# Moving the V transposes of later groups from TensorE to DMA transposes of 16-bit planes

A Trainium2 kernel in raw Bass, reviewed for correctness before it was run.

## The reference

~~~python
import numpy as np
import jax
import jax.numpy as jnp
def _softmax(x, axis=-1):
    return jax.nn.softmax(x, axis=axis)
def _gelu(x):
    return jax.nn.gelu(x, approximate=True)
def _silu(x):
    return jax.nn.silu(x)
def _sigmoid(x):
    return jax.nn.sigmoid(x)
def _layernorm(x, axis=-1, eps=1e-05):
    m = jnp.mean(x, axis=axis, keepdims=True)
    v = jnp.var(x, axis=axis, keepdims=True)
    return (x - m) / jnp.sqrt(v + eps)
def _scatter_add(tgt, idx, src, axis=0):
    return tgt.at[idx].add(src)
def _segment_sum(src, seg, n):
    return jax.ops.segment_sum(src, seg, n)
kernel_name = 'mk_pixart_resid_d1_seqx_r4_c5c29e'
def setup_inputs(seed: int=0):
    np.random.seed(seed)
    _w = jnp.asarray
    def _rec_inputs():
        import jax
        import jax.numpy as jnp
        _rk = jax.random.key(seed)
        x = -0.0002928 + 1 * jax.random.normal(jax.random.fold_in(_rk, 1), (8, 256, 512), jnp.float32)
        _lenS = 256 - jax.random.randint(jax.random.fold_in(_rk, 7), (8,), 0, max(1, 256 // 4) + 1, jnp.int32)
        _lenS2 = 256 - jax.random.randint(jax.random.fold_in(_rk, 8), (8,), 0, max(1, 256 // 4) + 1, jnp.int32)
        _ctx_2048P = jax.random.normal(jax.random.fold_in(_rk, 11), (8, 16, 512), jnp.float32)
        _ctx_2048c = jax.random.dirichlet(jax.random.fold_in(_rk, 511), 0.3 * jnp.ones((16,), jnp.float32), (8, 256))
        _ctx_2048t = jnp.einsum('bsk,bkd->bsd', _ctx_2048c, _ctx_2048P)
        _ctx_2048t = _ctx_2048t * jax.lax.rsqrt(jnp.mean(jnp.square(_ctx_2048t)) + 1e-12) * 0.953939
        ctx_2048 = -1.39393e-06 + 0.999914 * (_ctx_2048t + 0.3 * jax.random.normal(jax.random.fold_in(_rk, 611), (8, 256, 512), jnp.float32))
        itok_B_779_1933 = jax.random.randint(jax.random.fold_in(_rk, 12), (8,), 779, 1934, jnp.int32)
        return (x, ctx_2048, itok_B_779_1933)
    x, ctx_2048, itok_B_779_1933 = _rec_inputs()
    def _L0_xcond_setup():
        import jax, jax.numpy as jnp
        import numpy as np
        NUM_HEADS = 8
        HEAD_DIM = 64
        AVG_K_LENGTH = 20
        SCALE = 1.0 / (HEAD_DIM ** 0.5 * float(np.log(AVG_K_LENGTH)))
        key = jax.random.key(seed)
        k1, k2, k3, k4 = jax.random.split(key, 4)
        B, HD, LQ, LK = (4, NUM_HEADS * HEAD_DIM, 512, 512)
        q = jax.random.normal(k1, (B, HD, LQ), dtype=jnp.float32)
        k = jax.random.normal(k2, (B, HD, LK), dtype=jnp.float32)
        v = jax.random.normal(k3, (B, HD, LK), dtype=jnp.float32)
        k_length = jax.random.randint(k4, (B,), 128, LK + 1, dtype=jnp.int32)
        return {'q': q, 'k': k, 'v': v, 'k_length': k_length}
    _L0_xcond_all = _L0_xcond_setup()
    _L0_xcond_in = {k: v for k, v in _L0_xcond_all.items() if k in ()}
    del _L0_xcond_all
    def _L0_ffn_setup():
        import jax, jax.numpy as jnp
        import numpy as np
        from jax import lax
        DIM = 512
        E = 8
        K = 2
        RANK = 32
        CAP_FACTOR = 1.25
        def gelu(x):
            return jax.nn.gelu(x, approximate=False)
        def _moe_forward(x, gate_w, w1, b1, w2, b2, wd, wu, sw1, sb1, sw2, sb2, swd, swu):
            B, S, D = x.shape
            T = B * S
            cap = max(1, int(T * CAP_FACTOR / E))
            xt = x.reshape(T, D)
            logits = xt @ gate_w
            probs_full = jax.nn.softmax(logits, axis=-1)
            top_p, top_i = lax.top_k(probs_full, K)
            out = jnp.zeros_like(xt)
            for k in range(K):
                e = top_i[:, k]
                w = top_p[:, k]
                onehot = jax.nn.one_hot(e, E, dtype=jnp.int32)
                pos_all = jnp.cumsum(onehot, axis=0) - 1
                pos = jnp.take_along_axis(pos_all, e[:, None], axis=1)[:, 0]
                keep = pos < cap
                pos_c = jnp.where(keep, pos, cap)
                buf = jnp.zeros((E, cap, D), x.dtype).at[e, pos_c].set(xt * keep[:, None].astype(x.dtype), mode='drop')
                h = gelu(jnp.einsum('ecd,edf->ecf', buf, w1) + b1[:, None, :])
                y = jnp.einsum('ecf,efd->ecd', h, w2) + b2[:, None, :]
                a = jnp.einsum('ecr,erd->ecd', gelu(jnp.einsum('ecd,edr->ecr', buf, wd)), wu)
                y = y + a
                tok = y[e, jnp.minimum(pos_c, cap - 1)]
                out = out + tok * keep[:, None].astype(x.dtype) * w[:, None]
            sh = gelu(xt @ sw1 + sb1) @ sw2 + sb2
            sh = sh + gelu(xt @ swd) @ swu
            out = out + 0.2 * sh
            return out.reshape(B, S, D)
        key = jax.random.key(seed)
        ks = jax.random.split(key, 16)
        s = 0.02
        d, h = (DIM, 4 * DIM)
        inp = {'x': jax.random.normal(ks[0], (4, 512, d), dtype=jnp.float32), 'gate_w': jax.random.normal(ks[1], (d, E), dtype=jnp.float32) * s, 'w1': jax.random.normal(ks[2], (E, d, h), dtype=jnp.float32) * s, 'b1': jnp.zeros((E, h), dtype=jnp.float32), 'w2': jax.random.normal(ks[3], (E, h, d), dtype=jnp.float32) * s, 'b2': jnp.zeros((E, d), dtype=jnp.float32), 'wd': jax.random.normal(ks[4], (E, d, RANK), dtype=jnp.float32) * s, 'wu': jax.random.normal(ks[5], (E, RANK, d), dtype=jnp.float32) * s, 'sw1': jax.random.normal(ks[6], (d, h), dtype=jnp.float32) * s, 'sb1': jnp.zeros((h,), dtype=jnp.float32), 'sw2': jax.random.normal(ks[7], (h, d), dtype=jnp.float32) * s, 'sb2': jnp.zeros((d,), dtype=jnp.float32), 'swd': jax.random.normal(ks[8], (d, RANK), dtype=jnp.float32) * s, 'swu': jax.random.normal(ks[9], (RANK, d), dtype=jnp.float32) * s}
        return inp
    _L0_ffn_all = _L0_ffn_setup()
    _L0_ffn_in = {k: v for k, v in _L0_ffn_all.items() if k in ('gate_w', 'w1', 'b1', 'w2', 'b2', 'wd', 'wu', 'sw1', 'sb1', 'sw2', 'sb2', 'swd', 'swu')}
    del _L0_ffn_all
    return {'x': x, 'ctx_2048': ctx_2048, 'itok_B_779_1933': itok_B_779_1933, 'L0_ffn_gate_w': _L0_ffn_in['gate_w'], 'L0_ffn_w1': _L0_ffn_in['w1'], 'L0_ffn_b1': _L0_ffn_in['b1'], 'L0_ffn_w2': _L0_ffn_in['w2'], 'L0_ffn_b2': _L0_ffn_in['b2'], 'L0_ffn_wd': _L0_ffn_in['wd'], 'L0_ffn_wu': _L0_ffn_in['wu'], 'L0_ffn_sw1': _L0_ffn_in['sw1'], 'L0_ffn_sb1': _L0_ffn_in['sb1'], 'L0_ffn_sw2': _L0_ffn_in['sw2'], 'L0_ffn_sb2': _L0_ffn_in['sb2'], 'L0_ffn_swd': _L0_ffn_in['swd'], 'L0_ffn_swu': _L0_ffn_in['swu']}
def reference(x, ctx_2048, itok_B_779_1933, L0_ffn_gate_w, L0_ffn_w1, L0_ffn_b1, L0_ffn_w2, L0_ffn_b2, L0_ffn_wd, L0_ffn_wu, L0_ffn_sw1, L0_ffn_sb1, L0_ffn_sw2, L0_ffn_sb2, L0_ffn_swd, L0_ffn_swu):
    import jax
    import jax.numpy as jnp
    def _L0_xcond_ref(q, k, v, k_length):
        import jax, jax.numpy as jnp
        import numpy as np
        NUM_HEADS = 8
        HEAD_DIM = 64
        AVG_K_LENGTH = 20
        SCALE = 1.0 / (HEAD_DIM ** 0.5 * float(np.log(AVG_K_LENGTH)))
        b, hd, lq = q.shape
        lk = k.shape[-1]
        d = hd // NUM_HEADS
        qh = q.reshape(b, NUM_HEADS, d, lq)
        kh = k.reshape(b, NUM_HEADS, d, lk)
        vh = v.reshape(b, NUM_HEADS, d, lk)
        s = SCALE * jnp.log(k_length.astype(jnp.float32))[:, None, None, None]
        attn = jnp.einsum('bhdq,bhdk->bhqk', qh, kh)
        attn = jax.nn.softmax(s * attn, axis=-1)
        out = jnp.einsum('bhqk,bhdk->bhdq', attn, vh)
        return out.reshape(b, hd, lq)
    def _L0_ffn_ref(x, gate_w, w1, b1, w2, b2, wd, wu, sw1, sb1, sw2, sb2, swd, swu):
        import jax, jax.numpy as jnp
        import numpy as np
        from jax import lax
        DIM = 512
        E = 8
        K = 2
        RANK = 32
        CAP_FACTOR = 1.25
        def gelu(x):
            return jax.nn.gelu(x, approximate=False)
        def _moe_forward(x, gate_w, w1, b1, w2, b2, wd, wu, sw1, sb1, sw2, sb2, swd, swu):
            B, S, D = x.shape
            T = B * S
            cap = max(1, int(T * CAP_FACTOR / E))
            xt = x.reshape(T, D)
            logits = xt @ gate_w
            probs_full = jax.nn.softmax(logits, axis=-1)
            top_p, top_i = lax.top_k(probs_full, K)
            out = jnp.zeros_like(xt)
            for k in range(K):
                e = top_i[:, k]
                w = top_p[:, k]
                onehot = jax.nn.one_hot(e, E, dtype=jnp.int32)
                pos_all = jnp.cumsum(onehot, axis=0) - 1
                pos = jnp.take_along_axis(pos_all, e[:, None], axis=1)[:, 0]
                keep = pos < cap
                pos_c = jnp.where(keep, pos, cap)
                buf = jnp.zeros((E, cap, D), x.dtype).at[e, pos_c].set(xt * keep[:, None].astype(x.dtype), mode='drop')
                h = gelu(jnp.einsum('ecd,edf->ecf', buf, w1) + b1[:, None, :])
                y = jnp.einsum('ecf,efd->ecd', h, w2) + b2[:, None, :]
                a = jnp.einsum('ecr,erd->ecd', gelu(jnp.einsum('ecd,edr->ecr', buf, wd)), wu)
                y = y + a
                tok = y[e, jnp.minimum(pos_c, cap - 1)]
                out = out + tok * keep[:, None].astype(x.dtype) * w[:, None]
            sh = gelu(xt @ sw1 + sb1) @ sw2 + sb2
            sh = sh + gelu(xt @ swd) @ swu
            out = out + 0.2 * sh
            return out.reshape(B, S, D)
        return _moe_forward(x, gate_w, w1, b1, w2, b2, wd, wu, sw1, sb1, sw2, sb2, swd, swu)
    x = x + _L0_xcond_ref(_layernorm(x, axis=-1), ctx_2048, ctx_2048, itok_B_779_1933)
    x = x + _L0_ffn_ref(_layernorm(x, axis=-1), L0_ffn_gate_w, L0_ffn_w1, L0_ffn_b1, L0_ffn_w2, L0_ffn_b2, L0_ffn_wd, L0_ffn_wu, L0_ffn_sw1, L0_ffn_sb1, L0_ffn_sw2, L0_ffn_sb2, L0_ffn_swd, L0_ffn_swu)
    return x
_drawn_inputs = setup_inputs
def setup_inputs(seed=0):
    import zlib
    import numpy as np
    out = dict(_drawn_inputs(seed))
    spreads = {'L0_ffn_b1': (0.0, 0.734),
     'L0_ffn_b2': (0.0, 0.387),
     'L0_ffn_sb1': (0.0, 0.8),
     'L0_ffn_sb2': (0.0, 0.545)}
    factors = {'L0_ffn_wd': 8.0, 'L0_ffn_wu': 8.0, 'L0_ffn_swd': 8.0, 'L0_ffn_swu': 8.0}
    for name, (base, spread) in spreads.items():
        noise = np.random.default_rng([zlib.crc32(name.encode()), seed]).standard_normal(out[name].shape)
        drawn = base * np.exp(spread * noise) if base else spread * noise
        out[name] = jnp.asarray(drawn.astype(out[name].dtype))
    for name, factor in factors.items():
        out[name] = (out[name] * factor).astype(out[name].dtype)
    return out
~~~

## The kernel before

This version passed the check below.

Parts that the change does not touch are left out, as marked.

~~~python
from contextlib import ExitStack
import concourse.bass as bass
from concourse import mybir
import itertools
import numpy as np
F32 = mybir.dt.float32
BF16 = mybir.dt.bfloat16
I32 = mybir.dt.int32
U16 = mybir.dt.uint16
ALU = mybir.AluOpType
ACT = mybir.ActivationFunctionType
X_AXIS = mybir.AxisListType.X
P = 128
B, C, L = 8, 256, 512
T, D = B * C, L
HEADS, HD = 8, 32
GROUPS = T // P
GH = P // HD
QT = L // P
UNITS = GH * QT
SCALE = 1.0 / (64 ** 0.5 * float(np.log(20)))
EPS = 1e-5
E, TOPK, RANK = 8, 2, 32
F = 4 * D
CAP = int(T * 1.25 / E)
SLOTS = TOPK * CAP
CH = SLOTS // P
KB, FB = D // P, F // P
PASS = 256
FIRST = [0, *range(1, GROUPS, PASS // P), GROUPS]
PASSES = len(FIRST) - 1
DROPPED = 1 << 14
STACK = 6
WIDE = RANK * 3
RANK_TILES = P // RANK
RANK_COLS = SLOTS // RANK_TILES
NX, NS = 4, 4
NPH = 8
NST = 3
WINDOWS = GROUPS // 2
SUMMED = [2, *range(4, GROUPS)]
EARLY = 8
LATE = 8
PREP = 3
AHEAD = 10
ONES = 3
PARTS = [0, 10, 14, GROUPS]
MOST = max(b - a for a, b in zip(PARTS, PARTS[1:]))
ROWS = T + SLOTS
TURNS = [(1, 2), (2, 2), (3, 12)]
# ... lines 51 to 57 left out
def work_order():
# ... lines 59 to 103 left out
    def max_rows(g):
        add("rows", g)
        for h in range(GH):
            yield
            add("row", g, h)
    def scores(first, last):
        for n in range(first, last):
            g, i = divmod(n, UNITS)
# ... lines 112 to 149 left out
    def exponentials_and_down(w):
        downs = [shared_down(w - 1, c) for c in range(len(groups_of(w - 1)))]
        last = w == WINDOWS - 1
        for k, g in enumerate((2 * w, 2 * w + 1)):
# ... lines 154 to 159 left out
                side = left_over[:]
                if not last:
                    side.append(prepare(g + 3, 2))
                score = scores((g + 1) * UNITS + UNITS - LATE, (g + 2) * UNITS)
            for i in range(UNITS):
                if g in SUMMED and i % 2 and i > GH:
                    sums.append((g * UNITS + i, (g, i // GH, i % GH // 2)))
                add("exp", g, i)
                if i >= (UNITS - EARLY if k else 2):
                    next(score, None)
                if k == 0:
                    if i == LATE + 2:
                        add("parts", g + 1)
                    elif i > LATE + 3:
                        next(rows, None)
                if last and k == 1 and i == 2:
                    add("first_stages")
                if i >= (ONES if k else 5):
                    one_of(side, 1 if k == 0 and i < LATE else 2)
                if not k or not last:
                    one_of(first_part)
                if last and (k or not side):
                    if early:
                        one_of(early, 4)
                    else:
                        one_of(placed)
                ready_sums(g * UNITS + i - 1)
                one_of(downs, 2 if k == 0 and i < 2 else 1)
                if i % GH == 2 and (i > GH or k == 1):
                    value_step(*divmod(g * QT + i // GH - 1, QT))
                    if i < GH and g - 1 in SUMMED:
# ... lines 191 to 195 left out
    def up_pass(w):
# ... lines 197 to 207 left out
            chain.append(rows2(a))
        left = [rows2(b)]
        if not more:
            chain += left
        ahead = prepare(a + 4) if a + 4 < GROUPS else iter(())
        for n, _ in enumerate(shared_up(w)):
            next(score, None)
            if n >= PREP:
                next(ahead, None)
            if n == 0:
                ready_sums(b * UNITS + UNITS)
            if n == ONES - 1:
                value_step(b, QT - 1)
                if b in SUMMED:
                    add("ones", b)
            if more and n in (2, 3):
                add("turn_v", a + n)
                if a + 4 < GROUPS and n == 3:
                    add("load", a + 4)
                    add("c_load", a + 4)
            if n >= UNITS - EARLY + 3:
                next(rows, None)
            if w == 0 and n == 13:
                add("wu", E)
            if n >= ONES - 1:
                one_of(chain, 1 if more and n < 9 else 2)
            if not more and n >= 9:
                one_of(placed, 2)
                if not chain:
                    one_of(routing, 6)
        one_of(chain, 99)
        for _ in ahead:
            pass
        left_over[:] = left if more else []
        if a + 5 < GROUPS:
# ... lines 243 to 442 left out
def build(nc, x, ctx_in, itok, gate_w, w1, b1, w2, b2, wd, wu, sw1, sb1, sw2, sb2, swd, swu, out):
    stack = ExitStack()
    with stack:
        def sb(name, shape, dt):
            return stack.enter_context(nc.sbuf_tensor(name, shape, dt))
        def sem(name):
            return stack.enter_context(nc.semaphore(name))
        mm, tr = nc.tensor.matmul, nc.tensor.transpose
        dv, ac, gp = nc.vector, nc.scalar, nc.gpsimd
        x_rows = x.rearrange("b c l -> (b c) l")
        ctx_rows = ctx_in.rearrange("b c l -> (b c) l")
        parts_dram = nc.dram_tensor("split_parts", [2, 4, P, L], BF16, kind="Internal").ap()
        xn_rows = nc.dram_tensor("normed_rows", [ROWS, 2 * D], BF16, kind="Internal").ap()
        table = nc.dram_tensor("slot_table", [E * SLOTS, 2], I32, kind="Internal").ap()
        w1h, w1l = sb("w1h", [P, KB, F], BF16), sb("w1l", [P, KB, F], BF16)
        w2h, w2l = sb("w2h", [P, FB, D], BF16), sb("w2l", [P, FB, D], BF16)
        wdf = sb("wdf", [P, KB, RANK], F32)
        wdh, wdl = sb("wdh", [P, KB, WIDE], BF16), sb("wdl", [P, KB, WIDE], BF16)
        wuf, wus = sb("wuf", [WIDE, D], F32), sb("wus", [P, D], BF16)
        hidden = sb("hidden", [P, 2 * FB * SLOTS], BF16)
        hh, hl = (hidden[:, k * FB * SLOTS:(k + 1) * FB * SLOTS].rearrange("p (f n) -> p f n", n=SLOTS) for k in range(2))
        hf = [sb(f"hf{i}", [P, SLOTS], F32) for i in range(2)]
        low = [sb(f"low{i}", [P, SLOTS], BF16) for i in range(2)]
        lowf = sb("lowf", [WIDE, SLOTS], F32)
        yout = [sb(f"yout{i}", [P, D], F32) for i in range(3)]
        ident = sb("ident", [P, P], F32)
        identb = sb("identb", [P, P], BF16)
        before = sb("before", [P, P], BF16)
        ones = sb("ones", [P, P], BF16)
        ones_f = sb("ones_f", [P, HD], F32)
        half, zero = sb("half", [P, 1], F32), sb("zero", [P, 1], F32)
        b1rows, b1cols = sb("b1rows", [P, P], F32), sb("b1cols", [P, E * FB], F32)
        sb1rows, sb1cols = sb("sb1rows", [FB, P], F32), sb("sb1cols", [P, FB], F32)
        b2f = sb("b2f", [E + 1, D], F32)
        b2parts = sb("b2parts", [E + 1, 3, D], BF16)
        gate = sb("gate", [P, KB, E], F32)
        logits = sb("logits", [P, GROUPS, E], F32)
        slots = sb("slots", [P, E, CH, 2], I32)
        counts, late_count = sb("counts", [1, TOPK * E], I32), sb("late_count", [1, 1], I32)
        base = nc.sbuf_base
        offset = [base + (-base) % 64]
        limit = nc.sbuf_usable_end
        def at(name, shape, dt, size):
            n = size
            for s in shape[1:]:
                n *= s
            t = nc.alloc_sbuf_tensor_at(name, shape, dt, offset=offset[0])
            offset[0] += n + (-n) % 64
            if offset[0] > limit:
# ... lines 492 to 502 left out
        QS, KS = zip(*[[at(f"{n}{i}", [P, GH, L], BF16, 2) for n in ("QS", "KS")] for i in range(NS)])
        VT = [at(f"VT{i}", [P, L], F32, 4) for i in range(2)]
# ... lines 505 to 514 left out
        MS = at("MS", [P, UNITS, HD], BF16, 2)
# ... lines 516 to 554 left out
        PB = stack.enter_context(nc.psum_tensor("banks", [P, 8, 512], F32))
        def bank(i):
            return PB[:, i, :]
        s_pool = sem("s_pool")
        s_dve = sem("s_dve")
        s_act = sem("s_act")
        s_fills = sem("s_fills")
        s_scale = sem("s_scale")
        s_b2 = sem("s_b2")
        s_bias, s_biasc = sem("s_bias"), sem("s_biasc")
        s_small = sem("s_small")
        s_x = [sem(f"s_xin{i}") for i in range(NX)]
        s_c = [sem(f"s_cin{i}") for i in range(2)]
        s_eps, s_rstd, s_eps2, s_rstd2 = (sem(n) for n in ("s_eps", "s_rstd", "s_eps2", "s_rstd2"))
        s_norm, s_xhi, s_xth = sem("s_norm"), sem("s_xhi"), sem("s_xth")
        s_xlo, s_clo, s_khi = sem("s_xlo"), sem("s_clo"), sem("s_khi")
        s_parts, s_first_parts = sem("s_parts"), [sem(f"s_first_parts{i}") for i in range(2)]
        s_stack = [sem(f"s_stack{i}") for i in range(NS)]
        s_vt, s_vtc = sem("s_vt"), sem("s_vtc")
        s_score, s_max, s_ms, s_rows, s_row = (sem(n) for n in ("s_score", "s_max", "s_ms", "s_rows", "s_row"))
        s_st, s_exp = sem("s_st"), sem("s_exp")
        s_sum, s_ones = sem("s_sum"), sem("s_ones")
        s_pv, s_den, s_attn, s_out = (sem(n) for n in ("s_pv", "s_den", "s_attn", "s_out"))
        s_x1st = [sem(f"s_x1st{i}") for i in range(NX)]
        s_x2, s_x2r = sem("s_x2"), sem("s_x2r")
        s_x2st = [sem(f"s_x2st{i}") for i in range(2)]
        s_x2t, s_x2tc, s_gate, s_logit, s_xt = (sem(n) for n in ("s_x2t", "s_x2tc", "s_gate", "s_logit", "s_xt"))
        s_rank, s_low, s_up, s_gelu, s_rgelu = (sem(n) for n in ("s_rank", "s_low", "s_up", "s_gelu", "s_rgelu"))
        s_hha, s_hl = sem("s_hha"), sem("s_hl")
        s_down, s_y = sem("s_down"), sem("s_y")
        s_yst = [sem(f"s_yst{i}") for i in range(3)]
        s_last = sem("s_last")
        s_hstage = [sem(f"s_hstage{i}") for i in range(8)]
        s_stage = [sem(f"s_stage{i}") for i in range(NST)]
# ... lines 589 to 599 left out
        CONSTANTS, FILLS = 9, NS + 3
# ... lines 601 to 665 left out
        def sync_program(sp):
            dma = nc.sync.dma_start
            def load_quarter(n):
                e, q = divmod(n, 8)
                src = (w1[e].rearrange("(k p) f -> p k f", p=P)[:, :, q * 512:q * 512 + 512] if q < 4
                       else w2[e].rearrange("(k p) d -> p k d", p=P)[:, (q - 4) * 4:(q - 4) * 4 + 4, :])
                dma(stage[n % NST][:, :].rearrange("p (a w) -> p a w", w=512), src).then_inc(s_stage[n % NST], 16)
            for unit in plan:
                kind = unit[0]
                if kind == "load":
                    g = unit[1]
                    rows = slice(P * g, P * g + P)
                    if g >= NX:
                        sp.wait_ge(s_x2, g - NX + 1)
                        sp.wait_ge(s_x1st[g % NX], 16 * (g // NX))
                    dma(xin[g % NX][:, :], x_rows[rows, :]).then_inc(s_x[g % NX], 16)
                elif kind == "c_load":
                    g = unit[1]
                    rows = slice(P * g, P * g + P)
                    if g >= 2:
                        sp.wait_ge(s_clo, g - 1)
                        sp.wait_ge(s_khi, g - 1)
                        sp.wait_ge(s_vt, g - 1)
                    dma(cin[g % 2][:, :], ctx_rows[rows, :]).then_inc(s_c[g % 2], 16)
                elif kind == "small":
                    dma(scale_i[:, :], itok.rearrange("(a b) -> a b", a=1).partition_broadcast(P).rearrange("p a b -> p (a b)")).then_inc(s_small, 16)
                    dma(gate[:, :, :], gate_w.rearrange("(k p) e -> p k e", p=P)).then_inc(s_small, 16)
                    dma(b1rows[:, :], b1.rearrange("e (c p) -> (e c) p", p=P)).then_inc(s_small, 16)
                    dma(sb1rows[:, :], sb1.rearrange("(c p) -> c p", p=P)).then_inc(s_small, 16)
                    dma(b2f[0:E, :], b2).then_inc(s_small, 16)
                    dma(b2f[E:E + 1, :], sb2.rearrange("(a d) -> a d", a=1)).then_inc(s_small, 16)
                elif kind == "store":
                    g = unit[1]
                    sp.wait_ge(s_xlo, g + 1)
                    sp.wait_ge(s_clo, g + 1)
                    sp.wait_ge(s_khi, g + 1)
                    dma(parts_dram[g].rearrange("a p c -> p a c"), split[g][:, :, :]).then_inc(s_first_parts[g], 16)
                elif kind == "bounce" and unit[1] < 2:
                    g = unit[1]
# ... lines 705 to 709 left out
                elif kind == "bounce":
                    g = unit[1]
                    s = g % NS
                    if g >= NS:
                        sp.wait_ge(s_st, UNITS * (g - NS + 1))
                    sp.wait_ge(s_xlo, g + 1)
                    sp.wait_ge(s_clo, g + 1)
                    sp.wait_ge(s_khi, g + 1)
                    if g >= 2:
                        sp.wait_ge(s_stack[(g - 2) % NS], 16 * STACK * ((g - 2) // NS + 1))
                    dma(parts_dram[g % 2].rearrange("a p c -> p a c"), split[g % 2][:, :, :]).then_inc(s_parts, 16)
                    sp.wait_ge(s_parts, 16 * (g - 1))
                    for dst, parts in ((QS[s], (0, 1, 0)), (KS[s], (2, 2, 3))):
# ... lines 723 to 725 left out
                elif kind == "w_load":
                    n = unit[1]
                    w, q = (sw1, n) if n < 4 else (sw2, n - 4)
                    src = (w.rearrange("(k p) f -> p k f", p=P)[:, :, q * 512:q * 512 + 512] if n < 4
                           else w.rearrange("(k p) d -> p k d", p=P)[:, q * 4:q * 4 + 4, :])
                    dma(hstage[n].rearrange("p (a w) -> p a w", w=512), src).then_inc(s_hstage[n], 16)
                elif kind == "rank_load":
                    dma(wdf[:, :, :], swd.rearrange("(k p) r -> p k r", p=P)).then_inc(s_wd, 16)
                    for j in range(3):
                        dma(wuf[j * RANK:(j + 1) * RANK, :], swu).then_inc(s_wu, 16)
                elif kind == "wd" and unit[1] < E:
                    e = unit[1]
                    sp.wait_ge(s_wdc, nth[unit] - 1)
                    dma(wdf[:, :, :], wd[e].rearrange("(k p) r -> p k r", p=P)).then_inc(s_wd, 16)
                elif kind == "wu":
                    e = unit[1]
                    if e == E:
                        sp.wait_ge(s_b2, 1)
                        sp.wait_ge(s_fills, FILLS)
                    else:
                        sp.wait_ge(s_wuc, nth[unit] - 1)
                        sp.wait_ge(s_down, down_no(PASSES - 1) if e == 0 else e_down_no(e - 1, KB - 1))
                        for j in range(3):
                            dma(wuf[j * RANK:(j + 1) * RANK, :], wu[e]).then_inc(s_wu, 16)
                    for j in range(3):
                        dma(wus[96 + j:97 + j, :], b2parts[e:e + 1, j, :]).then_inc(s_rankb, 16)
                elif kind == "resid":
                    g = unit[1]
                    sp.wait_ge(s_out, g + 1)
                    dma(out[P * g:P * g + P, :], xin[g % NX][:, :]).then_inc(s_x1st[g % NX], 16)
                elif kind == "x2_lo":
                    g = unit[1]
                    sp.wait_ge(s_x2r, g + 1)
                    dma(xn_rows[P * g:P * g + P, :], x2r[g % 2][:, :, :].rearrange("p a d -> p (a d)")).then_inc(s_x2st[g % 2], 16)
                elif kind == "start_routing":
                    sp.wait_ge(s_iota, 6)
                    dma(table.rearrange("(e c p) two -> p e c two", p=P, c=CH),
                        empty[:, :, :].rearrange("p (e c) two -> p e c two", e=E)).then_inc(s_fill, 16)
                elif kind == "spare_rows":
                    sp.wait_ge(s_zero, 1)
                    for c in range(CH):
                        rows = slice(T + c * P, T + c * P + P)
                        dma(xn_rows[rows, :], zrows).then_inc(s_spare, 16)
                        dma(out[rows, :], zrows.bitcast(F32)).then_inc(s_spare, 16)
                elif kind == "first_stages":
                    sp.wait_ge(s_exp, UNITS * (GROUPS - 1))
                    for n in range(NST):
                        load_quarter(n)
                elif kind == "experts":
                    sp.wait_ge(s_pv, GROUPS * QT)
                    sp.wait_ge(s_exp, GROUPS * UNITS)
                    sp.wait_ge(s_logit, GROUPS)
                    sp.wait_ge(s_xt, GROUPS)
                    sp.wait_ge(s_scatter, 16 * GROUPS * TOPK)
                    of_all = table.rearrange("(e c p) two -> p e c two", p=P, c=CH)
                    dma(slots[:, 0, :, :], of_all[:, 0, :, :]).then_inc(s_table, 16)
                    dma(slots[:, 1:E, :, :], of_all[:, 1:E, :, :]).then_inc(s_others, 16)
                elif kind == "turn_x":
                    _, e, c = unit
# ... lines 785 to 787 left out
                    for a, turned in enumerate((eth[e % 2], etl[e % 2])):
                        dma(turned[:, :, c * P:c * P + P], xg[:, c, a * D:a * D + D], transpose=True).then_inc(s_turned, 16)
                elif kind == "y_turn":
                    _, e, d = unit
# ... lines 792 to 794 left out
                    for a in range(2):
                        dma(turned_rows[a][:, :, d * P:d * P + P], y_part(d, a), transpose=True).then_inc(s_yturn, 16)
                elif kind == "e_split":
                    j = unit[1]
# ... lines 799 to 814 left out
        def pool_program(pool):
# ... lines 816 to 831 left out
            for unit in plan:
# ... lines 833 to 841 left out
                elif kind == "fills":
# ... lines 843 to 849 left out
                    if unit[1] == 0:
                        continue
                    gp.memset(wus[96:P, :], 0.0).then_inc(s_fills, 1)
                    pool.wait_ge(s_fills, NS + 1)
                    for i in range(2):
                        gp.memset(low[i][96:P, :], 1.0).then_inc(s_fills, 1)
                        pool.wait_ge(s_fills, NS + 2 + i)
                elif kind == "w_lo":
                    _, n, a = unit
# ... lines 859 to 874 left out
                elif kind == "start_routing":
                    gp.iota(rank_of_e[:, :], pattern=[[-1, E]], base=E, channel_multiplier=0,
                            allow_small_or_imprecise_dtypes=True).then_inc(s_iota, 1)
                    gp.iota(first_slot[:, :], pattern=[[SLOTS, E]], base=0, channel_multiplier=0,
                            allow_small_or_imprecise_dtypes=True).then_inc(s_iota, 1)
                    gp.memset(empty[:, :, 1], 0).then_inc(s_iota, 1)
                    gp.iota(empty[:, :, 0].rearrange("p (e c) -> p e c", c=CH), pattern=[[0, E], [P, CH]], base=T,
# ... lines 882 to 884 left out
                elif kind == "spare_rows":
                    pool.wait_ge(s_khi, GROUPS - 1)
                    pool.wait_ge(s_clo, GROUPS - 1)
                    pool.wait_ge(s_vtc, GROUPS - 1)
                    gp.memset(zrows, 0.0).then_inc(s_zero, 1)
                elif kind == "scatter":
# ... lines 891 to 900 left out
                elif kind == "gather":
# ... lines 902 to 915 left out
                    for c in range(CH):
                        gp.indirect_dma_start(out=xg[:, c, :], out_offset=None, in_=xn_rows,
                                              in_offset=bass.IndirectOffsetOnAxis(ap=slots[:, e, c, 0:1], axis=0),
                                              bounds_check=ROWS - 1, oob_is_err=True).then_inc(s_gather[c], 16)
                elif kind == "e_y":
                    _, e, c = unit
# ... lines 922 to 930 left out
        def act_program(act):
            act.wait_ge(s_pool, CONSTANTS)
            for unit in plan:
                kind = unit[0]
                if kind == "x_hi" and unit[1] != 1 or kind == "k_hi":
                    g = unit[1]
                    if g >= 2:
                        act.wait_ge(s_stack[(g - 2) % NS], 16 * STACK * ((g - 2) // NS + 1))
                    if g == 2:
                        act.wait_ge(s_score, UNITS)
                    act.wait_ge(s_c[g % 2], 16 * (g // 2 + 1))
                    ac.activation(split[g % 2][:, 2, :], cin[g % 2][:, :], ACT.Copy).then_inc(s_khi, 1)
                    if g >= 2:
                        act.wait_ge(s_norm, g - 1)
                        ac.activation(split[g % 2][:, 0, :], xn[:, :], ACT.Copy).then_inc(s_xhi, 1)
                elif kind == "fills" and unit[1] == 0:
                    act.wait_ge(s_scale, 1)
                    ac.activation(scales[:, :], scale_f[:, :], ACT.Ln).then_inc(s_act, 1)
                elif kind == "scales":
                    ac.activation(zero[:, :], half[:, :], ACT.Exp, scale=0.0)
                elif kind == "turn_v":
                    g = unit[1]
                    act.wait_ge(s_vt, g + 1)
                    if g >= 2:
                        act.wait_ge(s_pv, QT * (g - 1))
                    ac.activation(VT[g % 2][:, :], bank(4), ACT.Copy).then_inc(s_vtc, 1)
                elif kind == "row":
                    _, g, h = unit
                    if h == 0:
                        act.wait_ge(s_rows, g + 1)
                    ac.activation(QS[g % NS][96:P, h, :], bank(3 if g % 2 else 4)[HD * h:HD * h + HD, :],
                                  ACT.Copy).then_inc(s_row, 1)
                elif kind == "exp":
                    _, g, i = unit
                    n = g * UNITS + i
                    act.wait_ge(s_st, n + 1)
                    if n == 0:
                        act.wait_ge(s_scale, 2)
                    if n >= NPH:
                        act.wait_ge(s_pv, (n - NPH) // GH + 1)
                    was_g, was_i = divmod(n - NPH, UNITS)
                    if was_g in SUMMED:
# ... lines 973 to 975 left out
                elif kind == "turn":
                    g = unit[1]
                    act.wait_ge(s_x2t, g + 1)
                    if g:
                        act.wait_ge(s_xt, g)
                        act.wait_ge(s_gate, g)
                    ac.activation(x2t[:, :, :].rearrange("p k t -> p (k t)"), bank(turn_bank[g]), ACT.Copy).then_inc(s_x2tc, 1)
                elif kind == "gate":
                    g = unit[1]
# ... lines 985 to 988 left out
                    if p >= 2:
                        act.wait_ge(s_up, up_no(p - 2, FB - 1))
                    ac.activation(xth[p % 2][:, :, col:col + P], x2t[:, :, :], ACT.Copy).then_inc(s_xth, 1)
                elif kind == "w_split":
                    n = unit[1]
# ... lines 994 to 996 left out
                    if n in (4, 6):
                        act.wait_ge(s_wlog, 4 if n == 4 else 8)
                    ac.activation(dst, hstage[n].rearrange("p (a w) -> p a w", w=512), ACT.Copy).then_inc(s_whi, 1)
                elif kind == "rank":
                    p = unit[1]
# ... lines 1002 to 1005 left out
                    w = P * len(groups_of(p))
                    ac.activation(lowf[:, 0:w], bank(b)[0:WIDE, 0:w], ACT.Gelu).then_inc(s_rgelu, 1)
                elif kind == "up":
                    _, p, fb = unit
# ... lines 1010 to 1017 left out
                    h_out = hf[n % 2][:, n % 4 // 2 * PASS:][:, 0:w]
                    ac.activation(h_out, bank(b)[:, 0:w], ACT.Gelu, bias=sb1cols[:, fb:fb + 1]).then_inc(s_gelu, 1)
                    if p < PASSES - 1:
                        act.wait_ge(s_gelu, n + 1)
                        if p and fb == 0:
                            act.wait_ge(s_down, down_no(p - 1))
                        ac.activation(shh[:, fb, 0:w], h_out, ACT.Copy).then_inc(s_hha, 1)
                elif kind == "y":
                    _, p, c = unit
# ... lines 1027 to 1030 left out
                    b = shared_bank_of["down", p, c]
                    ac.activation(yout[n % 3][:, :], bank(b), ACT.Copy, scale=0.2).then_inc(s_y, 1)
                elif kind == "route" and unit[2] == 2:
                    part = unit[1]
                    gs = slice(PARTS[part], PARTS[part + 1])
                    act.wait_ge(s_rsub, part + 1)
                    ac.activation(probs[:, gs, :], probs[:, gs, :], ACT.Exp).then_inc(s_rexp, 1)
                elif kind == "e_split":
                    j = unit[1]
# ... lines 1040 to 1045 left out
                    else:
                        if q == 4:
                            act.wait_ge(s_down, down_no(PASSES - 1) if e == 0 else e_down_no(e - 1, KB - 1))
                        dst = w2h[:, (q - 4) * 4:(q - 4) * 4 + 4, :]
                    ac.activation(dst, stage[j % NST][:, :].rearrange("p (a w) -> p a w", w=512), ACT.Copy).then_inc(s_whi, 1)
                elif kind == "e_rank":
                    e = unit[1]
# ... lines 1053 to 1067 left out
                elif kind == "e_down" and unit[3] == FB - 1:
# ... lines 1069 to 1078 left out
                    elif skip:
                        ac.activation(yT[:, d, skip:CAP], bank(b0)[:, skip:CAP], ACT.Copy)
                        ac.activation(yT[:, d, CAP:SLOTS], bank(b0 + 1)[:, 0:CAP], ACT.Copy).then_inc(s_ytc, 1)
                    else:
                        ac.activation(by_choice(yT[:, d, :]), PB[:, b0:b0 + 2, 0:CAP], ACT.Copy).then_inc(s_ytc, 1)
                elif kind == "e_y":
                    _, e, c = unit
# ... lines 1086 to 1108 left out
        def dve_program(dve):
# ... lines 1110 to 1115 left out
            for unit in plan:
# ... lines 1117 to 1155 left out
                elif kind == "c_lo":
                    g = unit[1]
                    dve.wait_ge(s_khi, g + 1)
                    dve.wait_ge(s_c[g % 2], 16 * (g // 2 + 1))
                    dv.tensor_tensor(split[g % 2][:, 3, :], cin[g % 2][:, :], split[g % 2][:, 2, :], ALU.subtract).then_inc(s_clo, 1)
                elif kind == "fills" and unit[1] == 0:
                    dve.wait_ge(s_small, 96)
                    dv.tensor_copy(scale_f[:, :], scale_i[:, :]).then_inc(s_scale, 1)
                elif kind == "scales":
                    dve.wait_ge(s_act, 1)
                    dv.tensor_scalar(scales[:, :], scales[:, :], SCALE, None, ALU.mult).then_inc(s_scale, 1)
                    dve.wait_ge(s_bias, 1)
                    dv.tensor_copy(b1cols[:, :], bank(5)[:, 0:P]).then_inc(s_biasc, 1)
                    dv.tensor_copy(sb1cols[:, :], bank(5)[:, P:P + FB]).then_inc(s_biasc, 1)
                elif kind == "b2_parts":
                    link(dv.tensor_copy(b2parts[:, 0, :], b2f[:, :]))
                    dve.wait_ge(s_dve, chain)
                    link(dv.tensor_tensor(b2f[:, :], b2f[:, :], b2parts[:, 0, :], ALU.subtract))
                    dve.wait_ge(s_dve, chain)
                    link(dv.tensor_copy(b2parts[:, 1, :], b2f[:, :]))
                    dve.wait_ge(s_dve, chain)
                    dv.tensor_tensor(b2parts[:, 2, :], b2f[:, :], b2parts[:, 1, :], ALU.subtract).then_inc(s_b2, 1)
                elif kind == "score":
                    _, g, i = unit
                    dve.wait_ge(s_score, nth[unit])
                    dv.reduce_max(rowmax[g % 2][:, i:i + 1], bank(score_bank[unit]), X_AXIS).then_inc(s_max, 1)
                elif kind == "parts":
                    g = unit[1]
                    dve.wait_ge(s_max, UNITS * (g + 1))
                    if g:
                        dve.wait_ge(s_rows, g)
                    mx = rowmax[g % 2][:, :]
                    link(dv.tensor_scalar(MS[:, :, 0], mx, -1.0, None, ALU.mult))
                    dve.wait_ge(s_dve, chain)
                    dv.scalar_tensor_tensor(MS[:, :, 1], mx, -1.0, MS[:, :, 0], ALU.mult, ALU.subtract).then_inc(s_ms, 1)
                elif kind == "sum":
                    _, g, t, j = unit
                    pairs = slice(2 * j * L, 2 * j * L + 2 * L)
# ... lines 1194 to 1203 left out
                elif kind == "den":
                    _, g, k = unit
                    by_block = rden[:, :].rearrange("p (b r) -> p b r", r=HD)
                    if k == 0:
                        dve.wait_ge(s_pv, QT * (g + 1))
                        if g in SUMMED:
                            dve.wait_ge(s_ones, SUMMED.index(g) + 1)
# ... lines 1211 to 1272 left out
                elif kind == "wu":
# ... lines 1274 to 1278 left out
                    dve.wait_ge(s_dve, chain)
                    dv.tensor_tensor(wus[64:96, :], wuf[64:96, :], wus[64:96, :], ALU.subtract).then_inc(s_wuc, 1)
                elif kind in ("rank", "e_rank"):
                    m = unit[1] if kind == "rank" else PASSES + unit[1]
# ... lines 1283 to 1297 left out
                elif kind == "up":
# ... lines 1299 to 1307 left out
                    else:
                        dve.wait_ge(s_gelu, n + 1)
                        if fb == 0:
                            dve.wait_ge(s_pv, GROUPS * QT)
                            dve.wait_ge(s_ones, len(SUMMED))
                        link(dv.tensor_copy(last_hh[:, fb, :], h_out))
# ... lines 1314 to 1432 left out
        def pe_program(pe):
# ... lines 1434 to 1469 left out
            for unit in plan:
# ... lines 1471 to 1475 left out
                elif kind == "turn_v":
                    g = unit[1]
                    pe.wait_ge(s_c[g % 2], 16 * (g // 2 + 1))
                    if g % 2:
                        pe.wait_ge(s_vtc, g)
                    elif g:
                        pe.wait_ge(s_max, nth["score", g, EARLY - 1])
                    for t in range(QT):
                        issued = tr(bank(4)[:, t * P:t * P + P], cin[g % 2][:, t * P:t * P + P], ident[:, :])
                    issued.then_inc(s_vt, 1)
                elif kind == "score":
                    _, g, i = unit
# ... lines 1488 to 1492 left out
                    elif i == 0:
                        pe.wait_ge(s_stack[s], 16 * STACK * (g // NS + 1))
                    if score_bank[unit] == 4 and i == 0 or score_bank[unit] in (2, 3) and i == UNITS - LATE:
                        pe.wait_ge(s_den, g - 1)
# ... lines 1497 to 1506 left out
                            issued = mm(bank(score_bank[unit]), split[g][rows, q, t * P:t * P + P], split[g][rows, c, :],
                                        start=k == 0, stop=k == 2)
                        issued.then_inc(s_score, 1)
                    else:
                        mm(bank(score_bank[unit]), QS[s][0:96, h, t * P:t * P + P], KS[s][0:96, h, :],
                           start=True, stop=True).then_inc(s_score, 1)
                elif kind == "rows":
                    g = unit[1]
                    pe.wait_ge(s_ms, g + 1)
                    if g % 2:
                        b = 3
                        if g > 1:
                            pe.wait_ge(s_den, g - 1)
                    else:
                        b = 4
                        pe.wait_ge(s_vtc, g + 2)
                    for t in range(QT):
                        for h in range(GH):
                            issued = mm(bank(b)[HD * h:HD * h + HD, t * P:t * P + P], MS[:, h * QT + t, :], identb[:, :],
                                        start=True, stop=True)
                    issued.then_inc(s_rows, 1)
                elif kind == "exp":
                    _, g, i = unit
                    t, h = divmod(i, GH)
                    s = g % NS
                    if i == 0 and g < NS:
                        pe.wait_ge(s_fills, g + 1)
                    if i == 0 and g == 0:
                        pe.wait_ge(s_stack[0], 16 * STACK)
                    if t == 0:
                        pe.wait_ge(s_row, GH * g + h + 1)
# ... lines 1538 to 1540 left out
                    else:
                        pe.wait_ge(s_exp, nth[was])
                    mm(bank(score_bank[unit]), KS[s][:, h, t * P:t * P + P], QS[s][:, h, :], start=True, stop=True).then_inc(s_st, 1)
                elif kind == "values":
                    _, g, t, k = unit
                    n0 = g * UNITS + t * GH
                    b_out, b_sum = (2, 3) if g % 2 else (4, 5)
                    if k == 0 or g in SUMMED:
                        pe.wait_ge(s_exp, n0 + GH)
                        if t == 0:
                            pe.wait_ge(s_vtc, g + 1)
                            pe.wait_ge(s_row, GH * (g + 1))
                            if g == 0:
# ... lines 1554 to 1563 left out
                    if k == 1:
                        issued.then_inc(s_pv, 1)
                elif kind == "ones":
                    g = unit[1]
                    pe.wait_ge(s_sum, sum_no(g, QT - 1, 1))
                    for h in range(GH):
                        issued = mm(bank(3 if g % 2 else 5)[HD * h:HD * h + HD, :], ones_f[:, :], prob_sum[:, h * L:h * L + L],
# ... lines 1571 to 1621 left out
                elif kind == "down":
                    _, p, c, fb = unit
                    cols = slice(c * P, c * P + P)
                    if fb == 0:
                        b_down = shared_bank(unit[:3])
                        pe.wait_ge(s_low, p + 1)
                        if p == 0 and c == 0:
                            pe.wait_ge(s_wuc, 1)
                            pe.wait_ge(s_rankb, 48)
                            pe.wait_ge(s_whi, 8)
# ... lines 1632 to 1768 left out
_INPUTS = ["x", "ctx_2048", "itok_B_779_1933", "L0_ffn_gate_w", "L0_ffn_w1", "L0_ffn_b1", "L0_ffn_w2", "L0_ffn_b2",
           "L0_ffn_wd", "L0_ffn_wu", "L0_ffn_sw1", "L0_ffn_sb1", "L0_ffn_sw2", "L0_ffn_sb2", "L0_ffn_swd", "L0_ffn_swu"]
def kernel(**inputs):
# ... lines 1772 to 1775 left out
    for name in _INPUTS:
        a = np.ascontiguousarray(inputs[name])
        arrays[f"in_{name}"] = a
        args.append(nc.dram_tensor(f"in_{name}", a.shape, mybir.dt.from_np(a.dtype), kind="ExternalInput").ap())
    out = nc.dram_tensor("out_rows", (ROWS, D), F32, kind="ExternalOutput").ap()
# ... lines 1781 to 1784 left out
~~~

## The change

From group 4 on, the context tile is no longer transposed by TensorE through PSUM bank 4. ScalarE splits each fp32 word of `cin` into two uint16 planes, the sync queue turns each plane with a DMA transpose, and VectorE interleaves the turned planes back into `VT`. Groups 0 to 3 keep the old path, because the two scratch buffers, widened from `b2f` and `wuf`, still hold bias and shared-expert data then. The aim is to free TensorE time, bank 4 and the up pass of this work.

~~~diff
--- before.py
+++ after.py
@@ -171,8 +171,14 @@
                     if i == LATE + 2:
                         add("parts", g + 1)
                     elif i > LATE + 3:
                         next(rows, None)
+                if i == 1 and k == 0 and w > 1:
+                    add("join_v", g + 1)
+                if i == 4 and not last:
+                    if k:
+                        add("join_v", g + 1)
+                    add("split_v", g + 2)
                 if last and k == 1 and i == 2:
                     add("first_stages")
                 if i >= (ONES if k else 5):
                     one_of(side, 1 if k == 0 and i < LATE else 2)
@@ -219,13 +225,13 @@
             if n == ONES - 1:
                 value_step(b, QT - 1)
                 if b in SUMMED:
                     add("ones", b)
-            if more and n in (2, 3):
+            if w == 0 and n in (2, 3):
                 add("turn_v", a + n)
-                if a + 4 < GROUPS and n == 3:
-                    add("load", a + 4)
-                    add("c_load", a + 4)
+            if n == 3 and a + 4 < GROUPS:
+                add("load", a + 4)
+                add("c_load", a + 4)
             if n >= UNITS - EARLY + 3:
                 next(rows, None)
             if w == 0 and n == 13:
                 add("wu", E)
@@ -457,9 +463,11 @@
         w1h, w1l = sb("w1h", [P, KB, F], BF16), sb("w1l", [P, KB, F], BF16)
         w2h, w2l = sb("w2h", [P, FB, D], BF16), sb("w2l", [P, FB, D], BF16)
         wdf = sb("wdf", [P, KB, RANK], F32)
         wdh, wdl = sb("wdh", [P, KB, WIDE], BF16), sb("wdl", [P, KB, WIDE], BF16)
-        wuf, wus = sb("wuf", [WIDE, D], F32), sb("wus", [P, D], BF16)
+        wuf_turned, wus = sb("wuf_turned", [P, D], F32), sb("wus", [P, D], BF16)
+        wuf = wuf_turned[0:WIDE, :]
+        turned_v = wuf_turned[:, :].bitcast(U16).rearrange("p (a c) -> p a c", a=2)
         hidden = sb("hidden", [P, 2 * FB * SLOTS], BF16)
         hh, hl = (hidden[:, k * FB * SLOTS:(k + 1) * FB * SLOTS].rearrange("p (f n) -> p f n", n=SLOTS) for k in range(2))
         hf = [sb(f"hf{i}", [P, SLOTS], F32) for i in range(2)]
         low = [sb(f"low{i}", [P, SLOTS], BF16) for i in range(2)]
@@ -472,9 +480,11 @@
         ones_f = sb("ones_f", [P, HD], F32)
         half, zero = sb("half", [P, 1], F32), sb("zero", [P, 1], F32)
         b1rows, b1cols = sb("b1rows", [P, P], F32), sb("b1cols", [P, E * FB], F32)
         sb1rows, sb1cols = sb("sb1rows", [FB, P], F32), sb("sb1cols", [P, FB], F32)
-        b2f = sb("b2f", [E + 1, D], F32)
+        b2f_planes = sb("b2f_planes", [P, D], F32)
+        b2f = b2f_planes[0:E + 1, :]
+        planes = b2f_planes[:, :].bitcast(U16).rearrange("p (a c) -> p a c", a=2)
         b2parts = sb("b2parts", [E + 1, 3, D], BF16)
         gate = sb("gate", [P, KB, E], F32)
         logits = sb("logits", [P, GROUPS, E], F32)
         slots = sb("slots", [P, E, CH, 2], I32)
@@ -569,9 +579,9 @@
         s_norm, s_xhi, s_xth = sem("s_norm"), sem("s_xhi"), sem("s_xth")
         s_xlo, s_clo, s_khi = sem("s_xlo"), sem("s_clo"), sem("s_khi")
         s_parts, s_first_parts = sem("s_parts"), [sem(f"s_first_parts{i}") for i in range(2)]
         s_stack = [sem(f"s_stack{i}") for i in range(NS)]
-        s_vt, s_vtc = sem("s_vt"), sem("s_vtc")
+        s_vt, s_vtc, s_vturn = sem("s_vt"), sem("s_vtc"), sem("s_vturn")
         s_score, s_max, s_ms, s_rows, s_row = (sem(n) for n in ("s_score", "s_max", "s_ms", "s_rows", "s_row"))
         s_st, s_exp = sem("s_st"), sem("s_exp")
         s_sum, s_ones = sem("s_sum"), sem("s_ones")
         s_pv, s_den, s_attn, s_out = (sem(n) for n in ("s_pv", "s_den", "s_attn", "s_out"))
@@ -756,8 +766,16 @@
                 elif kind == "x2_lo":
                     g = unit[1]
                     sp.wait_ge(s_x2r, g + 1)
                     dma(xn_rows[P * g:P * g + P, :], x2r[g % 2][:, :, :].rearrange("p a d -> p (a d)")).then_inc(s_x2st[g % 2], 16)
+                elif kind == "split_v":
+                    g = unit[1]
+                    if g == NS:
+                        sp.wait_ge(s_wuc, 1)
+                    sp.wait_ge(s_vt, g + 1)
+                    sp.wait_ge(s_vtc, g)
+                    for a in range(2):
+                        dma(turned_v[:, a, :].rearrange("p (t c) -> p t c", c=P), planes[:, a, :], transpose=True).then_inc(s_vturn, 16)
                 elif kind == "start_routing":
                     sp.wait_ge(s_iota, 6)
                     dma(table.rearrange("(e c p) two -> p e c two", p=P, c=CH),
                         empty[:, :, :].rearrange("p (e c) two -> p e c two", e=E)).then_inc(s_fill, 16)
@@ -953,8 +971,16 @@
                     act.wait_ge(s_vt, g + 1)
                     if g >= 2:
                         act.wait_ge(s_pv, QT * (g - 1))
                     ac.activation(VT[g % 2][:, :], bank(4), ACT.Copy).then_inc(s_vtc, 1)
+                elif kind == "split_v":
+                    g = unit[1]
+                    act.wait_ge(s_c[g % 2], 16 * (g // 2 + 1))
+                    if g == NS:
+                        act.wait_ge(s_b2, 1)
+                    else:
+                        act.wait_ge(s_vturn, 16 * 2 * (g - NS))
+                    ac.activation(planes, cin[g % 2][:, :].bitcast(U16).rearrange("p (c a) -> p a c", a=2), ACT.Copy).then_inc(s_vt, 1)
                 elif kind == "row":
                     _, g, h = unit
                     if h == 0:
                         act.wait_ge(s_rows, g + 1)
@@ -1174,8 +1200,13 @@
                     dve.wait_ge(s_dve, chain)
                     link(dv.tensor_copy(b2parts[:, 1, :], b2f[:, :]))
                     dve.wait_ge(s_dve, chain)
                     dv.tensor_tensor(b2parts[:, 2, :], b2f[:, :], b2parts[:, 1, :], ALU.subtract).then_inc(s_b2, 1)
+                elif kind == "join_v":
+                    g = unit[1]
+                    dve.wait_ge(s_vturn, 16 * 2 * (g - NS + 1))
+                    dve.wait_ge(s_pv, QT * (g - 1))
+                    dv.tensor_copy(VT[g % 2][:, :].bitcast(U16).rearrange("p (c a) -> p a c", a=2), turned_v).then_inc(s_vtc, 1)
                 elif kind == "score":
                     _, g, i = unit
                     dve.wait_ge(s_score, nth[unit])
                     dv.reduce_max(rowmax[g % 2][:, i:i + 1], bank(score_bank[unit]), X_AXIS).then_inc(s_max, 1)
@@ -1518,9 +1549,9 @@
                         if g > 1:
                             pe.wait_ge(s_den, g - 1)
                     else:
                         b = 4
-                        pe.wait_ge(s_vtc, g + 2)
+                        pe.wait_ge(s_vtc, min(g + 2, NS))
                     for t in range(QT):
                         for h in range(GH):
                             issued = mm(bank(b)[HD * h:HD * h + HD, t * P:t * P + P], MS[:, h * QT + t, :], identb[:, :],
                                         start=True, stop=True)
~~~

## The check

The check is the build for the chip, then a run in the instruction-level simulator with its race detector on. The run must end, and the outputs must be finite and agree with the reference within bounds. The ways it can end:

A. it passes
B. a data race: two accesses to the same memory (SBUF, PSUM or DRAM) that nothing orders, a PSUM bank conflict among them
C. a semaphore race: a wait that different increments can meet, or an increment or clear that is not ordered with a wait and can change what the wait sees
D. deadlock or hang: instructions wait on each other for ever, whether the build finds the cycle, the simulator stops, or the run times out
E. NaN or inf turns up in an output or on the way
F. wrong values: finite, but they differ from the reference by more than the check allows
G. a read of memory that was never written or still holds another tile's data, or an access out of bounds
H. the build refuses the kernel: no space, an operand or instruction that the hardware rules do not allow, or a check of the builder such as low-precision accumulation
I. the chip stops the program with an error

## The review, before the run

**Schedule.** With w from 1 to 7, `split_v g + 2` gives groups 4 to 15 once each. `join_v` gives the even groups at k = 1, i = 4. It gives the odd groups at k = 0, i = 1 of the next window, and `w > 1` leaves out group 3. This needs `exponentials_and_down` never to run with w = 0, since that would emit `split_v 2` and negative waits. The caller is not shown. The offsets `g - NS`, the test `g == NS` and `w > 1` all agree with a first window of 1.

**planes.**
- ACT writes and the DMA reads after `sp.wait_ge(s_vt, g + 1)`.
- Reuse waits on `s_vturn` at 32·(g−4), which is every earlier transpose.
- The first use waits on `s_b2`, raised by the last reader of `b2f`.

**turned_v.**
- The first write waits on `s_wuc`, raised by the last read of the shared `wuf`.
- Later writes wait on `s_vtc >= g`, so join g−1 has finished reading.
- `join_v` waits on `s_vturn` at 32·(g−3), the full count of both DMAs. The next pair cannot start before that join, so counts do not mix.
- Expert 0's `wuf` load waits on the last shared `s_down`. TensorE reaches that after `values` of group 15 waited on `s_vtc >= 16`, so join 15 is done.

**VT.** `dve.wait_ge(s_pv, QT * (g - 1))` covers group g−2, the former owner. `values` still waits on `s_vtc >= g + 1`.

**cin.**
- `c_load g` waits on `s_vt >= g - 1`, which now means split g−2 has read the tile.
- `split_v` waits on the matching `s_c` count.
- `spare_rows` waits on `s_vtc >= 15`, which implies split 14.

**Two producers on one semaphore.**
- `s_vt` takes 4 from PE and then 12 from ACT. ACT's own `turn_v 3` waited on `s_vt >= 4`, so the order is fixed.
- `s_vtc` takes 4 from ACT and then 12 from DVE. Join 4 follows a DMA that waited on `s_vtc >= 4`.
- Both totals stay 16.

**Bank 4.** Even `rows` waits on `min(g + 2, NS)`, enough for the remaining PE turns. Scores in that bank are covered by `s_ms`, which follows every `s_max` of the group. `values` still waits on `s_row`, and the `s_den` wait on the scores is unchanged.

**Deadlock.**
- The new waits point to earlier units of the plan, or to the same unit on another engine.
- Join 2w+2 at k = 1, i = 4 needs `values(2w, 3)`, placed at i = 2.
- Join 2w+1 needs `values(2w-1, 3)`, placed in the preceding up pass.
- Split 2w+2 needs `c_load 2w+2`, issued at n = 3 of that pass. Split 2w+3 needs a load that appears to sit at its end, in lines left out.

**Layout and numerics.**
- The transpose gives `out[p, t, c] = in[c, 128t + p]`, the layout the PE turn left in `VT`.
- Plane 0 is the low half on both the split and the join.
- uint16 values up to 65535 pass exactly through fp32 arithmetic, so the words come back bit for bit.
- All 128 partitions and both planes are written before they are read.

**Build.**
- Widening `wuf` and `b2f` to 128 partitions costs no bytes per partition.
- One semaphore is added.
- The transposes stay on the sync queue, one of the HWDGE queues that the Trainium skill's "DMA: Bandwidth & Descriptors" requires for plain DMA transposes. That page also asks for 2-byte elements and 32-byte SBUF alignment.
- `planes` lies after the 4-byte `half` and `zero`, so its alignment depends on the allocator's padding.
- A destination whose `t` and `c` dims could merge differs from the strided transposes visible elsewhere.

Least trusted: the DMA transpose from `planes` to `turned_v` (alignment, dtype, access pattern). After it comes the unseen first value of w.

Chances: A 0.66, B 0.07, C 0.03, D 0.06, E 0.01, F 0.04, G 0.03, H 0.09, I 0.01.

Forecast: A

## The result

The version passed the check. It also gave the right result on a Trainium2 chip.

## Which parts matter

Each of these was run through the same check:

- the change without its part at lines 957 to 957 (from `elif kind == "row":`) of the kernel before: deadlocked ("DeadlockException: Deadlock detected! / simulate(): machine quiescent with 19 timeline(s) still parked — deadlock: /   core 0 I-1200: parked on SemWait { wait: SyncWait { sync_type: semaphore, id: 117, ant_name: Some("s_eps2"), wait_mode: sem_ge_imm, wait_value: Some(3), wait_reg: None }, receive_overhead_ns: 35 }")
- the change without its part at lines 1178 to 1522 (from `elif kind == "score":`) of the kernel before: deadlocked ("DeadlockException: Deadlock detected! / simulate(): machine quiescent with 55 timeline(s) still parked — deadlock: /   core 0 I-1202: parked on SemWait { wait: SyncWait { sync_type: semaphore, id: 115, ant_name: Some("s_eps"), wait_mode: sem_ge_imm, wait_value: Some(7), wait_reg: None }, receive_overhead_ns: 35 }")

## Why

The version passed the check and gave the right result on a Trainium2 chip. Each place below rests on a line of code; the two runs with a part left out test the two new producers, the second together with the bank 4 wait.

**Totals on shared semaphores.** `s_vt` gets 4 increments from TensorE (`turn_v` 0 to 3) and 12 from ScalarE (`split_v` 4 to 15). `s_vtc` gets 4 from ScalarE and 12 from VectorE. Each group still raises each by one, so old waits such as `pe.wait_ge(s_vtc, g + 1)` keep their meaning.

**First run: ScalarE `split_v` left out.** `s_vt` then stops at 4, and sync parks at `split_v` 4 on `sp.wait_ge(s_vt, g + 1)`, a wait for 5 that nothing later can meet. VectorE would stop at `join_v` 4 on `s_vturn`. The run deadlocked. The printed waiter, on `s_eps2`, is one of 19, and its code is left out.

**Second run: lines 1178 to 1522 left out.** This range covers both `join_v` and the `min(g + 2, NS)` wait. `s_vtc` then stops at 4. `split_v` 4 passes; `split_v` 5, at k = 1, i = 4 of window 1, waits for 5. Load 6 stands later on the same queue, at n = 3 of the next up pass. That fits the printed wait for 7 on `s_eps`, though that code is also left out.

**The bank 4 wait.** Keeping `g + 2` alone was not run. `rows` 4, which appears to stand near the end of the up pass of w = 1 (the line that sets its group is left out), would need join 5, which the plan places at k = 0, i = 1 of window 2. VectorE must first get through the rest of that up pass, which needs TensorE. By the code this should deadlock. With `min(g + 2, NS)` the wait asks only that ScalarE has emptied bank 4 of the remaining PE turns.

**Scratch reuse.** ScalarE rewrites `planes` after `act.wait_ge(s_vturn, 16 * 2 * (g - NS))`, so every earlier transpose has finished. Sync rewrites `turned_v` after `sp.wait_ge(s_vtc, g)`, so join g−1 has read it. `s_b2` and `s_wuc` guard the first use. Dropping the reuse wait on `s_vturn` or on `s_vtc` should give a race (not run); whether other waits already order the first use was not worked out.

**The join.** Its wait is 32·(g−3), the full count of both DMAs, and the next pair cannot start before this join. A factor of 16 would admit a half-landed pair at group 4 and, from group 5 on, a pair that had not started (not run). `dve.wait_ge(s_pv, QT * (g - 1))` frees `VT[g % 2]`. For join 4 that is 12, met by `value_step` (2, 3) at k = 1, i = 2, two iterations before.

**Bits and layout.** The split and the join use the same `"p (c a) -> p a c"`, so the halves return to their places. uint16 values survive fp32 arithmetic exactly. Both paths give `out[p, t, c] = in[c, 128t + p]`.

**Not settled.** Why `planes` meets the transpose's alignment is not shown. The caller that fixes the first window is left out; the pass only agrees with no split being emitted for groups 2 and 3.

## On a chip

The chip run gave the right result, so the transposes and the 16-bit copies held there in that run. The Trainium skill's "DMA: Bandwidth & Descriptors" says transposes from two streams in flight together can silently corrupt both outputs; every `transpose=True` printed here is in `sync_program`, but parts of the kernel are left out. Nothing shown tells how many chip runs were made.

## The review in hindsight

The forecast of A was right. The step that the runs bear on was the tally "`s_vt` takes 4 from PE and then 12 from ACT", with the same for `s_vtc`, beside the reuse waits on `s_vturn` and `s_vtc`, which no run tested alone. Both leave-out runs bear on that tally: with either new producer gone, a wait for 5 has no source.

The review named the transpose operand and the first window as its open points. The caller and the allocator's padding are not printed, so neither could be closed by reading.

One weakness is real but harmless. On bank 4 it said `min(g + 2, NS)` is "enough" and did not work out what the old `g + 2` would do under the new schedule. Placing `rows` 4 and join 5 in plan order indicates that this edit is needed for progress, though it was not run alone.

## What to carry to other kernels

When a change moves the later trips of a job to another engine but keeps the old semaphores, count the increments per producer and compare the total with every old wait; here, taking away either new producer (the second together with the bank 4 wait) deadlocked the kernel. For several DMAs on one semaphore, wait for the sum of their full counts and make sure no later DMA can add to it before the counted ones have landed; the DMA skill page explains why a partial count does not tell which bytes have landed.
